# A change to a kernel

A Trainium2 kernel in raw Bass. Each change is traced through the code before it is run; then its result is given, and at the end why.

## The reference

~~~python
import numpy as np
import jax
import jax.numpy as jnp
def _softmax(x, axis=-1):
    return jax.nn.softmax(x, axis=axis)
def _gelu(x):
    return jax.nn.gelu(x, approximate=True)
def _silu(x):
    return jax.nn.silu(x)
def _sigmoid(x):
    return jax.nn.sigmoid(x)
def _layernorm(x, axis=-1, eps=1e-5):
    m = jnp.mean(x, axis=axis, keepdims=True)
    v = jnp.var(x, axis=axis, keepdims=True)
    return (x - m) / jnp.sqrt(v + eps)
def _scatter_add(tgt, idx, src, axis=0):
    return tgt.at[idx].add(src)
def _segment_sum(src, seg, n):
    return jax.ops.segment_sum(src, seg, n)
kernel_name = 'mk_adj_resnorm_d1_adj_512_8852c8'
def setup_inputs(seed: int = 0):
    np.random.seed(seed)
    _w = jnp.asarray
    def _rec_inputs():
        import jax
        import jax.numpy as jnp
        _gk = jax.random.key(seed)
        x = -0.000929 + 1 * jax.random.normal(jax.random.fold_in(_gk, 1), (8, 2048, 512), jnp.float32)
        _a = jax.random.bernoulli(jax.random.fold_in(_gk, 2), 0.0078125, (2048, 2048))
        adj = _a.astype(jnp.int32)
        return x, adj
    x, adj = _rec_inputs()
    def _L0_gnn_setup():
        import jax, jax.numpy as jnp
        import numpy as np
        B, K, DIN, DOUT = (32, 64, 512, 512)
        key = jax.random.key(seed)
        k1, k2, k3, k4 = jax.random.split(key, 4)
        x = jax.random.normal(k1, (B, K, DIN), dtype=jnp.float32)
        adj = jax.random.randint(k2, (K, K), 0, 2, dtype=jnp.int32)
        W = jax.random.normal(k3, (DOUT, 2 * DIN), dtype=jnp.float32) * 0.02
        b = jax.random.normal(k4, (DOUT,), dtype=jnp.float32) * 0.02
        return {'x': x, 'adj': adj, 'W': W, 'b': b}
    _L0_gnn_all = _L0_gnn_setup()
    _L0_gnn_in = {k: v for k, v in _L0_gnn_all.items() if k in ('W', 'b', )}
    del _L0_gnn_all
    return {
        "x": x,
        "adj": adj,
        "L0_gnn_W": _L0_gnn_in["W"],
        "L0_gnn_b": _L0_gnn_in["b"],
    }
def reference(x, adj, L0_gnn_W, L0_gnn_b):
    import jax
    import jax.numpy as jnp
    def _L0_gnn_ref(x, adj, W, b):
        import jax, jax.numpy as jnp
        import numpy as np
        B, K, DIN, DOUT = (32, 64, 512, 512)
        Din = x.shape[-1]
        Wi, Wj = (W[:, :Din], W[:, Din:])
        mi = jnp.einsum('bkd,od->bko', x, Wi)
        mj = jnp.einsum('bkd,od->bko', x, Wj)
        a = adj.astype(x.dtype)
        deg = a.sum(axis=1)
        out = deg[None, :, None] * (mi + b) + jnp.einsum('ij,bjo->bio', a, mj)
        return out
    x = _layernorm(x + _L0_gnn_ref(x, adj, L0_gnn_W, L0_gnn_b), axis=-1)
    return x
_drawn_inputs = setup_inputs
def setup_inputs(seed=0):
    import zlib
    import numpy as np
    out = dict(_drawn_inputs(seed))
    spreads = {}
    factors = {}
    for name, (base, spread) in spreads.items():
        noise = np.random.default_rng([zlib.crc32(name.encode()), seed]).standard_normal(out[name].shape)
        drawn = base * np.exp(spread * noise) if base else spread * noise
        out[name] = jnp.asarray(drawn.astype(out[name].dtype))
    for name, factor in factors.items():
        out[name] = (out[name] * factor).astype(out[name].dtype)
    return out
~~~

## The kernel

This version passes the check below.

~~~python
import concourse.bass as bass
from concourse import mybir
from contextlib import ExitStack
def bass_adj_resnorm(nc, x, xt, adjt, wt, b, out):
    fp32 = mybir.dt.float32
    fp32r = mybir.dt.float32r
    bf16 = mybir.dt.bfloat16
    i32 = mybir.dt.int32
    u32 = mybir.dt.uint32
    i8 = mybir.dt.int8
    ALU = mybir.AluOpType
    ACT = mybir.ActivationFunctionType
    AX = mybir.AxisListType
    NB, N, D = x.shape
    DO = wt.shape[2]
    P = 128
    NT = N // P
    DK = D // P
    IB = N // DO
    TPB = DO // P
    GT = 4
    AB = 4
    NG = NT // GT
    NP = NT // 2
    TILES = NB * NT
    WARM_UP = 28
    NATIVE = 2
    LN = 7
    EPS = 1e-5
    HI_BITS = 0xFFFFF000
    S = 4096.0
    x_tiles = x.rearrange("b (t p) d -> (b t) p d", p=P)
    out_tiles = out.rearrange("b (t p) d -> (b t) p d", p=P)
    ctx = ExitStack()
    with ctx:
        def sb(name, shape, dt):
            return ctx.enter_context(nc.sbuf_tensor(name, shape, dt))
        def pb(name):
            return ctx.enter_context(nc.psum_tensor(name, [P, 512], fp32))
        def sem(name):
            return ctx.enter_context(nc.semaphore(name))
        mi_dram = nc.dram_tensor("mi_dram", [TILES, P, DO], fp32, kind="Internal").ap()
        adjT8 = sb("adjT8", [P, NT, N], i8)
        adjT = [sb(f"adjT{s}", [P, NT, P], fp32r) for s in range(2)]
        mj_hi = sb("mj_hi", [P, NT, DO], fp32r)
        mj_lo = sb("mj_lo", [P, NT, DO], fp32r)
        W_hi = sb("W_hi", [P, 2 * DK, DO], fp32r)
        W_lo = sb("W_lo", [P, 2 * DK, DO], fp32r)
        W_df = sb("W_df", [P, 2 * DK, DO], fp32r)
        x_raw = [sb(f"x_raw{s}", [P, D], fp32) for s in range(2)]
        x_top = sb("x_top", [P, D], fp32)
        x_hi = [sb(f"x_hi{s}", [P, D], fp32r) for s in range(2)]
        x_lo = [sb(f"x_lo{s}", [P, D], fp32r) for s in range(2)]
        x_df = [sb(f"x_df{s}", [P, D], fp32r) for s in range(2)]
        cross = [sb(f"cross{h}", [P, DO], fp32) for h in range(2)]
        mj = sb("mj", [P, DO], fp32)
        mi = sb("mi", [P, DO], fp32)
        mi_in = [sb(f"mi_in{s}", [P, DO], fp32) for s in range(2)]
        r = [sb(f"r{s}", [P, D], fp32) for s in range(GT)]
        adj_in = [sb(f"adj_in{s}", [P, DO], i32) for s in range(AB)]
        deg_part = [sb(f"deg_part{s}", [P, DO], fp32r) for s in range(2)]
        bias = sb("bias", [P, DO], fp32)
        deg = sb("deg", [P, NT], fp32)
        ones = sb("ones", [P, 2], fp32r)
        warm = sb("warm", [P, P], bf16)
        stats = sb("stats", [P, 6], fp32)
        mean_var = sb("mean_var", [P, 2], fp32)
        var_eps = sb("var_eps", [P, 1], fp32)
        std = sb("std", [P, 1], fp32)
        inv0 = sb("inv0", [P, 1], fp32)
        newton = sb("newton", [P, 2], fp32)
        inv_std = sb("inv_std", [P, 1], fp32)
        main_ps = [pb(f"main_ps{h}") for h in range(2)]
        cross_ps = [pb(f"cross_ps{h}") for h in range(2)]
        agg_ps = [pb(f"agg_ps{s}") for s in range(2)]
        deg_ps = pb("deg_ps")
        w_stage = [r[0], r[1], r[2], r[3], mi_in[0], mi_in[1], x_top, mi]
        scratch = [adjT8[:, 2 * q:2 * q + 2, N // 2:N].bitcast(fp32) for q in range(NT // 2)]
        w_top = scratch
        x_first = [adj_in[2][:, :].bitcast(fp32), adj_in[3][:, :].bitcast(fp32)]
        def halves(ap):
            return ap.rearrange("p (a d) -> p a d", a=2)
        w_loaded = [sem(f"w_loaded{c}") for c in range(2 * DK)]
        w_top_ready = sem("w_top_ready")
        w_hi_ready = sem("w_hi_ready")
        w_lo_ready = sem("w_lo_ready")
        w_ready = sem("w_ready")
        x_first_loaded = [sem(f"x_first_loaded{s}") for s in range(NATIVE)]
        b_loaded = sem("b_loaded")
        x_loaded = [sem(f"x_loaded{s}") for s in range(2)]
        x_top_ready = sem("x_top_ready")
        x_rest_ready = sem("x_rest_ready")
        x_parts_ready = sem("x_parts_ready")
        x_df_ready = sem("x_df_ready")
        cross_done = sem("cross_done")
        cross_ready = sem("cross_ready")
        main_done = sem("main_done")
        mj_ready = sem("mj_ready")
        mj_hi_ready = sem("mj_hi_ready")
        mj_lo_ready = sem("mj_lo_ready")
        mi_ready = sem("mi_ready")
        mi_stored = sem("mi_stored")
        mi_loaded = [sem(f"mi_loaded{s}") for s in range(2)]
        r_loaded = [sem(f"r_loaded{s}") for s in range(GT)]
        adj_loaded = [sem(f"adj_loaded{s}") for s in range(AB)]
        adj_cast = sem("adj_cast")
        deg_part_ready = sem("deg_part_ready")
        deg_in_psum = sem("deg_in_psum")
        deg_ready = sem("deg_ready")
        adjT_ready = sem("adjT_ready")
        zeroed = sem("zeroed")
        mib_ready = sem("mib_ready")
        res_ready = sem("res_ready")
        agg_done = sem("agg_done")
        sum_ready = sem("sum_ready")
        ln_step = sem("ln_step")
        std_ready = sem("std_ready")
        norm_ready = sem("norm_ready")
        last_stored = sem("last_stored")
        out_stored = [sem(f"out_stored{s}") for s in range(GT)]
        block = ctx.enter_context(nc.Block())
        CHUNKS = IB * NT
        PROJ_CHUNKS = [0, 0, 2, 2, 2, 2, 2, 2, 2, 2, 2, 2, 2, 2, 2, 2]
        AGG_CHUNKS = [2, 3, 3, 3, 3, 3, 3, 4, 4, 4, 4, 0, 0, 0, 0, 0]
        def proj_chunks(t):
            first = sum(PROJ_CHUNKS[:t])
            return range(first, first + PROJ_CHUNKS[t])
        def agg_chunks(i):
            first = sum(PROJ_CHUNKS) + sum(AGG_CHUNKS[:i])
            return range(first, first + AGG_CHUNKS[i])
        def over_batches(eng, batch):
            batch(0)
            with eng.Fori(1, NB - 1) as bt:
                batch(bt)
            batch(NB - 1)
        def over_groups(eng, zero, final, group):
            if zero:
                for g in range(NG):
                    group(g)
            elif final:
                with eng.Fori(0, NG - 1) as g:
                    group(g)
                group(NG - 1)
            else:
                with eng.Fori(0, NG) as g:
                    group(g)
        def known(*v):
            return all(isinstance(a, int) for a in v)
        @block.sync
        def _(sp):
            def load_chunk(c):
                if c >= AB:
                    sp.wait_ge(adj_cast, c - AB + 1)
                    sp.wait_ge(deg_part_ready, c - AB + 1)
                sp.dma_start(adj_in[c % AB][:, :], adjt[c // NT, c % NT]).then_inc(adj_loaded[c % AB], 16)
            def store_mi(n):
                sp.wait_ge(mi_ready, n + 1)
                sp.dma_start(mi_dram[n], mi[:, :]).then_inc(mi_stored, 16)
            sp.dma_start(x_first[0], xt[0]).then_inc(x_first_loaded[0], 16)
            for c in range(DK + 1, 2 * DK):
                sp.dma_start(w_stage[c][:, :], wt[c]).then_inc(w_loaded[c], 16)
            sp.dma_start(x_first[1], xt[1]).then_inc(x_first_loaded[1], 16)
            for c in range(DK):
                sp.dma_start(w_stage[c][:, :], wt[c]).then_inc(w_loaded[c], 16)
            for s in range(2):
                sp.dma_start(x_raw[s][:, :], xt[NATIVE + s]).then_inc(x_loaded[s], 16)
            sp.dma_start(bias[:, :], b.partition_broadcast(P)).then_inc(b_loaded, 16)
            for c in range(2):
                load_chunk(c)
            for n in range(NATIVE):
                sp.wait_ge(main_done, NATIVE + n + 1)
                load_chunk(2 + n)
                store_mi(n)
            def load_mi(m, u):
                sp.dma_start(mi_in[u % 2][:, :], mi_dram[m]).then_inc(mi_loaded[u % 2], 16)
            def load_r(m, u):
                sp.dma_start(r[u][:, :], x_tiles[m]).then_inc(r_loaded[u], 16)
            def batch(bt):
                zero = known(bt) and bt == 0
                final = known(bt) and bt == NB - 1
                base = NT * bt
                def first_loads():
                    if zero:
                        sp.wait_ge(w_ready, 2 * DK)
                        sp.wait_ge(main_done, 2 * NATIVE)
                    sp.wait_ge(mi_stored, 16 * (base + 2))
                    for u in range(2):
                        load_mi(base + u, u)
                    for u in range(GT - 1):
                        if not zero:
                            sp.wait_ge(out_stored[u], 16 * NG * bt)
                        load_r(base + u, u)
                def proj(g):
                    for u in range(GT):
                        if zero and GT * g + u < NATIVE:
                            continue
                        if zero:
                            for c in proj_chunks(GT * g + u)[:-1]:
                                load_chunk(c + AB)
                        store_mi(base + GT * g + u)
                        if zero:
                            load_chunk(proj_chunks(GT * g + u)[-1] + AB)
                        if known(g) and g == NG - 1 and u == 1:
                            first_loads()
                over_groups(sp, zero, True, proj)
                def agg(g):
                    for u in range(GT):
                        i = GT * g + u
                        m = base + i
                        begin = known(g) and g == 0
                        ending = known(g) and g == NG - 1
                        if begin and u == 0:
                            sp.wait_ge(mi_stored, 16 * (base + NT))
                        if not (ending and u >= GT - 2):
                            sp.wait_ge(res_ready, m + 1)
                            load_mi(m + 2, u)
                        if not (ending and u >= 1):
                            if not (zero and begin and u == 0):
                                sp.wait_ge(out_stored[(u + 3) % GT], 16 * (NG * bt + g + (u + 3) // GT))
                            load_r(m + 3, (u + 3) % GT)
                        if zero:
                            for c in agg_chunks(i):
                                if c + AB < CHUNKS:
                                    load_chunk(c + AB)
                        sp.wait_ge(norm_ready, m + 1)
                        if final and ending and u == GT - 1:
                            sp.dma_start(out_tiles[m, :, 0:DO // 2], r[u][:, 0:DO // 2]).then_inc(out_stored[u], 16)
                        else:
                            sp.dma_start(out_tiles[m], r[u][:, :]).then_inc(out_stored[u], 16)
                agg(0)
                if zero:
                    for g in range(1, NG - 1):
                        agg(g)
                else:
                    with sp.Fori(1, NG - 1) as g:
                        agg(g)
                agg(NG - 1)
            over_batches(sp, batch)
            for u in range(GT):
                sp.wait_ge(out_stored[u], 16 * NG * NB)
        @block.gpsimd
        def _(pool):
            pool.memset(warm[:, :], 0.0).then_inc(zeroed, 1)
            pool.memset(ones[:, :].bitcast(fp32), 1.0).then_inc(zeroed, 1)
            def difference(n, s):
                pool.wait_ge(x_parts_ready, 2 * (n - NATIVE) + 2)
                pool.tensor_tensor(x_df[s][:, :], x_top[:, :], x_lo[s][:, :].bitcast(fp32),
                                   ALU.subtract).then_inc(x_df_ready, 1)
            def rest_of_mj(n, t):
                pool.wait_ge(mj_hi_ready, n + 1)
                pool.tensor_tensor(mj_lo[:, bass.ds(t, 1), :].rearrange("p t d -> p (t d)"), mj[:, :],
                                   mj_hi[:, bass.ds(t, 1), :].rearrange("p t d -> p (t d)").bitcast(fp32),
                                   ALU.subtract).then_inc(mj_lo_ready, 1)
            def add_bias(m, u, turn):
                pool.wait_ge(mi_loaded[u % 2], turn)
                pool.tensor_tensor(mi_in[u % 2][:, :], mi_in[u % 2][:, :], bias[:, :], ALU.add).then_inc(mib_ready, 1)
            difference(NATIVE, 0)
            def batch(bt):
                zero = known(bt) and bt == 0
                final = known(bt) and bt == NB - 1
                def proj(g):
                    for u in range(GT):
                        if zero and GT * g + u < NATIVE:
                            continue
                        n = NT * bt + GT * g + u
                        if not (final and known(g) and g == NG - 1 and u == GT - 1):
                            difference(n + 1, (u + 1) % 2)
                        rest_of_mj(n, GT * g + u)
                over_groups(pool, zero, final, proj)
                if zero:
                    pool.wait_ge(b_loaded, 16)
                with pool.Fori(0, NP) as k:
                    for u in range(2):
                        add_bias(NT * bt + 2 * k + u, u, 16 * (NP * bt + k + 1))
            over_batches(pool, batch)
        @block.tensor
        def _(pe):
            def project_native(n, h):
                into = main_ps[h] if n == 0 else cross_ps[h]
                if h == 0:
                    pe.wait_ge(x_first_loaded[n], 16)
                for k in range(DK):
                    c = (1 - h) * DK + k
                    if n == 0:
                        pe.wait_ge(w_loaded[c], 16)
                    last = nc.tensor.matmul(into[:, :], x_first[n][:, k * P:(k + 1) * P], w_stage[c][:, :],
                                            start=(k == 0), stop=(k == DK - 1))
                last.then_inc(main_done, 1)
            def project(n, s, h, first):
                half = 1 - h
                if first:
                    pe.wait_ge(w_ready, (h + 1) * DK)
                if h == 0:
                    pe.wait_ge(x_df_ready, n - NATIVE + 1)
                if first:
                    pe.wait_ge(mj_ready if h == 0 else mi_ready, NATIVE)
                else:
                    pe.wait_ge(cross_ready, 2 * (n - NATIVE) - 1 + h)
                for k in range(DK):
                    last = nc.tensor.matmul(cross_ps[h][:, :], x_df[s][:, k * P:(k + 1) * P],
                                            W_df[:, half * DK + k, :], start=(k == 0), stop=(k == DK - 1))
                last.then_inc(cross_done, 1)
                if first:
                    pe.wait_ge(w_hi_ready, (h + 1) * DK)
                    pe.wait_ge(w_lo_ready, (h + 1) * DK)
                pe.wait_ge(mj_ready if h == 0 else mi_ready, n)
                for k in range(DK):
                    nc.tensor.matmul(main_ps[h][:, :], x_hi[s][:, k * P:(k + 1) * P],
                                     W_hi[:, half * DK + k, :], start=(k == 0), stop=False)
                    last = nc.tensor.matmul(main_ps[h][:, :], x_lo[s][:, k * P:(k + 1) * P],
                                            W_lo[:, half * DK + k, :], start=False, stop=(k == DK - 1))
                last.then_inc(main_done, 1)
            def degrees(q):
                pe.wait_ge(deg_part_ready, NT * (q + 1))
                for t in range(TPB):
                    last = nc.tensor.matmul(deg_ps[:, 2 * t:2 * t + 2], deg_part[q % 2][:, t * P:(t + 1) * P], ones[:, :],
                                            start=True, stop=True)
                last.then_inc(deg_in_psum, 1)
            def aggregate(bt, i, s, first, wait_free):
                m = NT * bt + i
                if wait_free:
                    pe.wait_ge(sum_ready, m - 1)
                pe.wait_ge(adjT_ready, m + 1)
                if first:
                    pe.wait_ge(mj_lo_ready, NT * bt + NT - 1 - NATIVE)
                for j in range(NT):
                    if first and j == NT - 1:
                        pe.wait_ge(mj_lo_ready, NT * bt + NT - NATIVE)
                    for part in (mj_hi, mj_lo):
                        last = nc.tensor.matmul(agg_ps[s][:, :], adjT[s][:, j, :], part[:, j, :],
                                                start=(j == 0 and part is mj_hi),
                                                stop=(j == NT - 1 and part is mj_lo))
                last.then_inc(agg_done, 1)
            def batch(bt):
                zero = known(bt) and bt == 0
                final = known(bt) and bt == NB - 1
                def proj(g):
                    for u in range(GT):
                        if zero and GT * g + u < NATIVE:
                            continue
                        n = NT * bt + GT * g + u
                        for h in range(2):
                            project(n, u % 2, h, zero and GT * g + u == NATIVE)
                            if zero and g == 2 and u == 3 and h == 0:
                                degrees(0)
                over_groups(pe, zero, False, proj)
                if zero:
                    for i in range(NT):
                        if i == 3:
                            degrees(1)
                        if i == 7:
                            degrees(2)
                        if i == 11:
                            degrees(3)
                        aggregate(0, i, i % 2, i == 0, i >= 2)
                else:
                    for i in range(2):
                        aggregate(bt, i, i, i == 0, True)
                    with pe.Fori(1, NP) as k:
                        for i in range(2):
                            aggregate(bt, 2 * k + i, i, False, True)
            pe.wait_ge(zeroed, 2)
            with pe.Fori(0, WARM_UP // 4) as _:
                for _ in range(4):
                    nc.tensor.matmul(agg_ps[0][:, 0:P], warm[:, :], warm[:, :], start=True, stop=True)
            for h in range(2):
                for n in range(NATIVE):
                    project_native(n, h)
            over_batches(pe, batch)
        @block.scalar
        def _(act):
            def copy_w_hi(c, order):
                act.wait_ge(w_top_ready, order + 1)
                nc.scalar.activation(halves(W_hi[:, c, :]), w_top[order], ACT.Copy).then_inc(w_hi_ready, 1)
            def native_mj_hi(n):
                act.wait_ge(main_done, n + 1)
                nc.scalar.activation(mj_hi[:, n, :], (main_ps if n == 0 else cross_ps)[0][:, :],
                                     ACT.Copy).then_inc(mj_hi_ready, 1)
            def native_mi(n):
                act.wait_ge(main_done, NATIVE + n + 1)
                if n:
                    act.wait_ge(mi_stored, 16 * n)
                nc.scalar.activation(mi[:, :], (main_ps if n == 0 else cross_ps)[1][:, :],
                                     ACT.Copy).then_inc(mi_ready, 1)
            def parts(n, s):
                act.wait_ge(x_top_ready, n - NATIVE + 1)
                if not (known(n) and n < NATIVE + 2):
                    act.wait_ge(main_done, 2 * n - 2)
                nc.scalar.activation(x_hi[s][:, :], x_top[:, :], ACT.Copy).then_inc(x_parts_ready, 1)
                act.wait_ge(x_rest_ready, n - NATIVE + 1)
                nc.scalar.activation(x_lo[s][:, :], x_raw[s][:, :], ACT.Copy, scale=S).then_inc(x_parts_ready, 1)
            def load_x(n, s):
                act.wait_ge(x_parts_ready, 2 * (n - NATIVE) - 2)
                act.dma_start(x_raw[s][:, :], xt[n]).then_inc(x_loaded[s], 16)
            def take_cross(n, h):
                act.wait_ge(cross_done, 2 * (n - NATIVE) + 1 + h)
                act.wait_ge(mj_ready if h == 0 else mi_ready, n)
                nc.scalar.activation(cross[h][:, :], cross_ps[h][:, :], ACT.Copy).then_inc(cross_ready, 1)
            def top_of_mj(n, t):
                act.wait_ge(mj_ready, n + 1)
                nc.scalar.activation(mj_hi[:, bass.ds(t, 1), :].rearrange("p t d -> p (t d)"), mj[:, :],
                                     ACT.Copy).then_inc(mj_hi_ready, 1)
            def cast_chunk(c):
                s = c % AB
                act.wait_ge(adj_loaded[s], 16 * (c // AB + 1))
                q, j = c // NT, c % NT
                nc.scalar.activation(adjT8[:, j, q * DO:(q + 1) * DO], adj_in[s][:, :], ACT.Copy).then_inc(adj_cast, 1)
            def widen(i, s, chunks):
                if chunks is not None:
                    act.wait_ge(adj_cast, chunks)
                nc.scalar.activation(adjT[s][:, :, :], adjT8[:, :, bass.ds(i * P, P)], ACT.Copy).then_inc(adjT_ready, 1)
            def root(m):
                act.wait_ge(ln_step, LN * m + 3)
                nc.scalar.activation(std[:, :], var_eps[:, :], ACT.Sqrt).then_inc(std_ready, 1)
            act.dma_start(w_stage[DK][:, :], wt[DK]).then_inc(w_loaded[DK], 16)
            for order in range(DK):
                copy_w_hi(DK + order, order)
            native_mj_hi(0)
            copy_w_hi(0, DK)
            native_mj_hi(1)
            parts(NATIVE, 0)
            load_x(NATIVE + 2, 0)
            native_mi(0)
            for order in range(1, DK):
                copy_w_hi(order, DK + order)
            native_mi(1)
            def batch(bt):
                zero = known(bt) and bt == 0
                final = known(bt) and bt == NB - 1
                def proj(g):
                    last_group = known(g) and g == NG - 1
                    for u in range(GT):
                        t = GT * g + u
                        n = NT * bt + t
                        if zero and t < NATIVE:
                            continue
                        if not (final and last_group and u == GT - 1) and (zero or not (known(g) and t == 0)):
                            parts(n + 1, (u + 1) % 2)
                        take_cross(n, 0)
                        if not (final and last_group and u >= GT - 3):
                            load_x(n + 3, (u + 1) % 2)
                        if zero:
                            for c in proj_chunks(t)[:-1]:
                                cast_chunk(c)
                        take_cross(n, 1)
                        top_of_mj(n, t)
                        if zero:
                            cast_chunk(proj_chunks(t)[-1])
                        if last_group and u in (0, 2):
                            widen(u // 2, u // 2, NT if zero else None)
                if zero:
                    for g in range(NG):
                        proj(g)
                else:
                    proj(0)
                    with act.Fori(1, NG - 1) as g:
                        proj(g)
                    proj(NG - 1)
                if zero:
                    for i in range(NT):
                        for c in agg_chunks(i):
                            cast_chunk(c)
                        if i < NT - 2:
                            act.wait_ge(agg_done, i + 1)
                            widen(i + 2, i % 2, NT * ((i + 2) // TPB + 1))
                        if i == NT - 1:
                            parts(NT + 1, 1)
                        root(i)
                else:
                    with act.Fori(0, NP - 1) as k:
                        for i in range(2):
                            m = NT * bt + 2 * k + i
                            act.wait_ge(agg_done, m + 1)
                            widen(2 * k + i + 2, i, None)
                            root(m)
                    for i in range(2):
                        if i == 1 and not final:
                            parts(NT * bt + NT + 1, 1)
                        root(NT * bt + NT - 2 + i)
            over_batches(act, batch)
            act.wait_ge(norm_ready, TILES + 1)
            act.dma_start(out_tiles[TILES - 1, :, DO // 2:DO], r[GT - 1][:, DO // 2:DO]).then_inc(last_stored, 16)
            act.wait_ge(last_stored, 16)
        @block.vector
        def _(dve):
            def split_w(c, order):
                top = w_top[order]
                dve.wait_ge(w_loaded[c], 16)
                nc.vector.tensor_scalar(top.bitcast(u32), halves(w_stage[c][:, :]).bitcast(u32),
                                        HI_BITS, None, ALU.bitwise_and).then_inc(w_top_ready, 1)
                dve.wait_ge(w_top_ready, order + 1)
                nc.vector.tensor_tensor(halves(W_lo[:, c, :]), halves(w_stage[c][:, :]), top,
                                        ALU.subtract).then_inc(w_lo_ready, 1)
                dve.wait_ge(w_lo_ready, order + 1)
                nc.vector.scalar_tensor_tensor(halves(W_df[:, c, :]), top, 1.0 / S,
                                               halves(W_lo[:, c, :]).bitcast(fp32),
                                               ALU.mult, ALU.subtract).then_inc(w_ready, 1)
            def native_mj_lo(n):
                dve.wait_ge(main_done, n + 1)
                dve.wait_ge(mj_hi_ready, n + 1)
                nc.vector.tensor_tensor(mj_lo[:, n, :], (main_ps if n == 0 else cross_ps)[0][:, :],
                                        mj_hi[:, n, :].bitcast(fp32), ALU.subtract).then_inc(mj_ready, 1)
            def split_x(n, s, turn):
                dve.wait_ge(x_loaded[s], turn)
                if not (known(n) and n == NATIVE):
                    dve.wait_ge(x_parts_ready, 2 * (n - NATIVE))
                    dve.wait_ge(x_df_ready, n - NATIVE)
                nc.vector.tensor_scalar(x_top[:, :].bitcast(u32), x_raw[s][:, :].bitcast(u32),
                                        HI_BITS, None, ALU.bitwise_and).then_inc(x_top_ready, 1)
                dve.wait_ge(x_top_ready, n - NATIVE + 1)
                nc.vector.tensor_tensor(x_raw[s][:, :], x_raw[s][:, :], x_top[:, :],
                                        ALU.subtract).then_inc(x_rest_ready, 1)
            def combine_mj(n):
                dve.wait_ge(main_done, 2 * n + 1)
                dve.wait_ge(cross_ready, 2 * (n - NATIVE) + 1)
                if not (known(n) and n == NATIVE):
                    dve.wait_ge(mj_lo_ready, n - NATIVE)
                nc.vector.scalar_tensor_tensor(mj[:, :], main_ps[0][:, :], 1.0 + 1.0 / S, cross[0][:, :],
                                               ALU.mult, ALU.subtract).then_inc(mj_ready, 1)
            def combine_mi(n):
                dve.wait_ge(main_done, 2 * n + 2)
                dve.wait_ge(cross_ready, 2 * (n - NATIVE) + 2)
                dve.wait_ge(mi_stored, 16 * n)
                nc.vector.scalar_tensor_tensor(mi[:, :], main_ps[1][:, :], 1.0 + 1.0 / S, cross[1][:, :],
                                               ALU.mult, ALU.subtract).then_inc(mi_ready, 1)
            def count_chunk(c):
                s = c % AB
                dve.wait_ge(adj_loaded[s], 16 * (c // AB + 1))
                q = c // NT
                part = deg_part[q % 2]
                if c % NT == 0:
                    if q >= 2:
                        dve.wait_ge(deg_in_psum, q - 1)
                    nc.vector.tensor_copy(part[:, :], adj_in[s][:, :]).then_inc(deg_part_ready, 1)
                else:
                    dve.wait_ge(deg_part_ready, c)
                    nc.vector.tensor_tensor(part[:, :], part[:, :].bitcast(fp32), adj_in[s][:, :],
                                            ALU.add).then_inc(deg_part_ready, 1)
            def take_degrees(q):
                dve.wait_ge(deg_in_psum, q + 1)
                nc.vector.tensor_copy(deg[:, q * TPB:(q + 1) * TPB],
                                      deg_ps[:, 0:2 * TPB].rearrange("p (t c) -> p t c", c=2)[:, :, 0]
                                      ).then_inc(deg_ready, 1)
            def residual(m, i, u, turn):
                dve.wait_ge(mib_ready, m + 1)
                dve.wait_ge(r_loaded[u], turn)
                if known(m) and m < NT:
                    dve.wait_ge(deg_ready, m // TPB + 1)
                nc.vector.scalar_tensor_tensor(r[u][:, :], mi_in[u % 2][:, :], deg[:, bass.ds(i, 1)], r[u][:, :],
                                               ALU.mult, ALU.add).then_inc(res_ready, 1)
            def normalise(m, u, s, last_tile):
                dve.wait_ge(res_ready, m + 1)
                dve.wait_ge(agg_done, m + 1)
                nc.vector.tensor_tensor(r[u][:, :], agg_ps[s][:, :], r[u][:, :], ALU.add).then_inc(sum_ready, 1)
                dve.drain()
                nc.vector.bn_stats(stats[:, :], r[u][:, :]).then_inc(ln_step, 1)
                dve.drain()
                nc.vector.bn_aggr(mean_var[:, :], stats[:, :]).then_inc(ln_step, 1)
                dve.wait_ge(ln_step, LN * m + 2)
                nc.vector.tensor_scalar_add(var_eps[:, :], mean_var[:, 1:2], EPS).then_inc(ln_step, 1)
                dve.wait_ge(std_ready, m + 1)
                nc.vector.reciprocal(inv0[:, :], std[:, :]).then_inc(ln_step, 1)
                dve.wait_ge(ln_step, LN * m + 4)
                nc.vector.scalar_tensor_tensor(newton[:, 0:1], inv0[:, :], var_eps[:, :], inv0[:, :],
                                               ALU.mult, ALU.mult).then_inc(ln_step, 1)
                dve.wait_ge(ln_step, LN * m + 5)
                nc.vector.tensor_scalar(newton[:, 1:2], newton[:, 0:1], -0.5, 1.5,
                                        ALU.mult, ALU.add).then_inc(ln_step, 1)
                dve.wait_ge(ln_step, LN * m + 6)
                nc.vector.tensor_tensor(inv_std[:, :], inv0[:, :], newton[:, 1:2], ALU.mult).then_inc(ln_step, 1)
                dve.wait_ge(ln_step, LN * m + 7)
                for cols in ((slice(0, DO // 2), slice(DO // 2, DO)) if last_tile else (slice(0, DO),)):
                    nc.vector.tensor_scalar(r[u][:, cols], r[u][:, cols], mean_var[:, 0:1], inv_std[:, :],
                                            ALU.subtract, ALU.mult).then_inc(norm_ready, 1)
            for order in range(DK):
                split_w(DK + order, order)
            native_mj_lo(0)
            split_w(0, DK)
            native_mj_lo(1)
            split_x(NATIVE, 0, 16)
            for order in range(1, DK):
                split_w(order, DK + order)
            split_x(NATIVE + 1, 1, 16)
            def batch(bt):
                zero = known(bt) and bt == 0
                final = known(bt) and bt == NB - 1
                def proj(g):
                    for u in range(GT):
                        t = GT * g + u
                        n = NT * bt + t
                        if zero and t < NATIVE:
                            continue
                        combine_mj(n)
                        if not (final and known(g) and g == NG - 1 and u >= GT - 2):
                            split_x(n + 2, u % 2, 16 * (NP * bt + 2 * g + u // 2 + 1))
                        if zero:
                            for c in proj_chunks(t)[:-1]:
                                count_chunk(c)
                        combine_mi(n)
                        if zero:
                            count_chunk(proj_chunks(t)[-1])
                        if zero and g == 3 and u == 1:
                            take_degrees(0)
                over_groups(dve, zero, final, proj)
                base = NT * bt
                residual(base, 0, 0, 16 * (NG * bt + 1))
                def agg(g):
                    for u in range(GT):
                        i = GT * g + u
                        m = base + i
                        if zero:
                            for c in agg_chunks(i):
                                count_chunk(c)
                            if i == 3:
                                take_degrees(1)
                            if i == 7:
                                take_degrees(2)
                            if i == 11:
                                take_degrees(3)
                        ending = known(g) and g == NG - 1 and u == GT - 1
                        if not ending:
                            residual(m + 1, i + 1, (u + 1) % GT, 16 * (NG * bt + g + 1 + (u + 1) // GT))
                        normalise(m, u, u % 2, final and ending)
                if zero:
                    for g in range(NG):
                        agg(g)
                else:
                    with dve.Fori(0, NG - 1) as g:
                        agg(g)
                    agg(NG - 1)
            over_batches(dve, batch)
def kernel(**inputs):
    import numpy as _np
    import concourse.bacc as _bacc
    from concourse import mybir as _mybir
    from concourse.bass_utils import run_bass_kernel_spmd as _run
    x = _np.asarray(inputs["x"])
    adj = _np.asarray(inputs["adj"])
    w = _np.asarray(inputs["L0_gnn_W"])
    nb, n, d = x.shape
    do = w.shape[0]
    p = 128
    laid = {
        "x": x,
        "xt": x.reshape(nb * n // p, p, d // p, p).transpose(0, 3, 2, 1).reshape(nb * n // p, p, d),
        "adjt": adj.reshape(n // do, do, n // p, p).transpose(0, 2, 3, 1),
        "wt": w.reshape(do, 2 * d // p, p).transpose(1, 2, 0),
        "b": _np.asarray(inputs["L0_gnn_b"]),
    }
    nc = _bacc.Bacc("TRN2", target_bir_lowering=False, num_devices=1, dynamic_dma_scratch_size=4096)
    arrays, args = {}, []
    for name in ("x", "xt", "adjt", "wt", "b"):
        a = _np.ascontiguousarray(laid[name])
        arrays[f"in_{name}"] = a
        args.append(nc.dram_tensor(f"in_{name}", a.shape, _mybir.dt.from_np(a.dtype), kind="ExternalInput").ap())
    args.append(nc.dram_tensor("out_0", x.shape, _mybir.dt.float32, kind="ExternalOutput").ap())
    bass_adj_resnorm(nc, *args)
    r = _run(nc, [arrays], core_ids=[0])
    return r.results[0]["out_0"]
~~~

## The check

Each version is built for the chip and then run in the instruction-level simulator with its race detector on. The run must end, and the outputs must be finite and agree with the reference within bounds. A version can fail by a data race, a semaphore race, a deadlock, NaN or inf, wrong values, a read of memory that it has not written, or a refusal by the build. The simulator fills memory that was never written with NaN and refuses most reads of bytes that still belong to an earlier tile.

## Change 1, to the kernel above

~~~diff
--- before.py
+++ after.py
@@ -93,7 +93,7 @@
         x_parts_ready = sem("x_parts_ready")
         x_df_ready = sem("x_df_ready")
         cross_done = sem("cross_done")
-        cross_ready = sem("cross_ready")
+        cross_ready = [sem(f"cross_ready{h}") for h in range(2)]
         main_done = sem("main_done")
         mj_ready = sem("mj_ready")
         mj_hi_ready = sem("mj_hi_ready")
@@ -109,7 +109,6 @@
         deg_ready = sem("deg_ready")
         adjT_ready = sem("adjT_ready")
         zeroed = sem("zeroed")
-        mib_ready = sem("mib_ready")
         res_ready = sem("res_ready")
         agg_done = sem("agg_done")
         sum_ready = sem("sum_ready")
@@ -162,9 +161,9 @@
             sp.dma_start(x_first[1], xt[1]).then_inc(x_first_loaded[1], 16)
             for c in range(DK):
                 sp.dma_start(w_stage[c][:, :], wt[c]).then_inc(w_loaded[c], 16)
+            sp.dma_start(bias[:, :], b.partition_broadcast(P)).then_inc(b_loaded, 16)
             for s in range(2):
                 sp.dma_start(x_raw[s][:, :], xt[NATIVE + s]).then_inc(x_loaded[s], 16)
-            sp.dma_start(bias[:, :], b.partition_broadcast(P)).then_inc(b_loaded, 16)
             for c in range(2):
                 load_chunk(c)
             for n in range(NATIVE):
@@ -251,9 +250,6 @@
                 pool.tensor_tensor(mj_lo[:, bass.ds(t, 1), :].rearrange("p t d -> p (t d)"), mj[:, :],
                                    mj_hi[:, bass.ds(t, 1), :].rearrange("p t d -> p (t d)").bitcast(fp32),
                                    ALU.subtract).then_inc(mj_lo_ready, 1)
-            def add_bias(m, u, turn):
-                pool.wait_ge(mi_loaded[u % 2], turn)
-                pool.tensor_tensor(mi_in[u % 2][:, :], mi_in[u % 2][:, :], bias[:, :], ALU.add).then_inc(mib_ready, 1)
             difference(NATIVE, 0)
             def batch(bt):
                 zero = known(bt) and bt == 0
@@ -267,11 +263,6 @@
                             difference(n + 1, (u + 1) % 2)
                         rest_of_mj(n, GT * g + u)
                 over_groups(pool, zero, final, proj)
-                if zero:
-                    pool.wait_ge(b_loaded, 16)
-                with pool.Fori(0, NP) as k:
-                    for u in range(2):
-                        add_bias(NT * bt + 2 * k + u, u, 16 * (NP * bt + k + 1))
             over_batches(pool, batch)
         @block.tensor
         def _(pe):
@@ -295,7 +286,7 @@
                 if first:
                     pe.wait_ge(mj_ready if h == 0 else mi_ready, NATIVE)
                 else:
-                    pe.wait_ge(cross_ready, 2 * (n - NATIVE) - 1 + h)
+                    pe.wait_ge(cross_ready[h], n - NATIVE)
                 for k in range(DK):
                     last = nc.tensor.matmul(cross_ps[h][:, :], x_df[s][:, k * P:(k + 1) * P],
                                             W_df[:, half * DK + k, :], start=(k == 0), stop=(k == DK - 1))
@@ -376,12 +367,6 @@
                 act.wait_ge(main_done, n + 1)
                 nc.scalar.activation(mj_hi[:, n, :], (main_ps if n == 0 else cross_ps)[0][:, :],
                                      ACT.Copy).then_inc(mj_hi_ready, 1)
-            def native_mi(n):
-                act.wait_ge(main_done, NATIVE + n + 1)
-                if n:
-                    act.wait_ge(mi_stored, 16 * n)
-                nc.scalar.activation(mi[:, :], (main_ps if n == 0 else cross_ps)[1][:, :],
-                                     ACT.Copy).then_inc(mi_ready, 1)
             def parts(n, s):
                 act.wait_ge(x_top_ready, n - NATIVE + 1)
                 if not (known(n) and n < NATIVE + 2):
@@ -392,10 +377,10 @@
             def load_x(n, s):
                 act.wait_ge(x_parts_ready, 2 * (n - NATIVE) - 2)
                 act.dma_start(x_raw[s][:, :], xt[n]).then_inc(x_loaded[s], 16)
-            def take_cross(n, h):
-                act.wait_ge(cross_done, 2 * (n - NATIVE) + 1 + h)
-                act.wait_ge(mj_ready if h == 0 else mi_ready, n)
-                nc.scalar.activation(cross[h][:, :], cross_ps[h][:, :], ACT.Copy).then_inc(cross_ready, 1)
+            def take_cross(n):
+                act.wait_ge(cross_done, 2 * (n - NATIVE) + 1)
+                act.wait_ge(mj_ready, n)
+                nc.scalar.activation(cross[0][:, :], cross_ps[0][:, :], ACT.Copy).then_inc(cross_ready[0], 1)
             def top_of_mj(n, t):
                 act.wait_ge(mj_ready, n + 1)
                 nc.scalar.activation(mj_hi[:, bass.ds(t, 1), :].rearrange("p t d -> p (t d)"), mj[:, :],
@@ -420,10 +405,8 @@
             native_mj_hi(1)
             parts(NATIVE, 0)
             load_x(NATIVE + 2, 0)
-            native_mi(0)
             for order in range(1, DK):
                 copy_w_hi(order, DK + order)
-            native_mi(1)
             def batch(bt):
                 zero = known(bt) and bt == 0
                 final = known(bt) and bt == NB - 1
@@ -436,13 +419,12 @@
                             continue
                         if not (final and last_group and u == GT - 1) and (zero or not (known(g) and t == 0)):
                             parts(n + 1, (u + 1) % 2)
-                        take_cross(n, 0)
+                        take_cross(n)
                         if not (final and last_group and u >= GT - 3):
                             load_x(n + 3, (u + 1) % 2)
                         if zero:
                             for c in proj_chunks(t)[:-1]:
                                 cast_chunk(c)
-                        take_cross(n, 1)
                         top_of_mj(n, t)
                         if zero:
                             cast_chunk(proj_chunks(t)[-1])
@@ -512,14 +494,27 @@
                                         ALU.subtract).then_inc(x_rest_ready, 1)
             def combine_mj(n):
                 dve.wait_ge(main_done, 2 * n + 1)
-                dve.wait_ge(cross_ready, 2 * (n - NATIVE) + 1)
+                dve.wait_ge(cross_ready[0], n - NATIVE + 1)
                 if not (known(n) and n == NATIVE):
                     dve.wait_ge(mj_lo_ready, n - NATIVE)
                 nc.vector.scalar_tensor_tensor(mj[:, :], main_ps[0][:, :], 1.0 + 1.0 / S, cross[0][:, :],
                                                ALU.mult, ALU.subtract).then_inc(mj_ready, 1)
+            def native_mi(n):
+                if n == 0:
+                    dve.wait_ge(b_loaded, 16)
+                else:
+                    dve.wait_ge(mi_stored, 16 * n)
+                dve.wait_ge(main_done, NATIVE + n + 1)
+                nc.vector.tensor_tensor(mi[:, :], (main_ps if n == 0 else cross_ps)[1][:, :], bias[:, :],
+                                        ALU.add).then_inc(mi_ready, 1)
+            def take_cross_less_bias(n):
+                dve.wait_ge(cross_done, 2 * (n - NATIVE) + 2)
+                dve.wait_ge(mi_ready, n)
+                nc.vector.tensor_tensor(cross[1][:, :], cross_ps[1][:, :], bias[:, :],
+                                        ALU.subtract).then_inc(cross_ready[1], 1)
             def combine_mi(n):
                 dve.wait_ge(main_done, 2 * n + 2)
-                dve.wait_ge(cross_ready, 2 * (n - NATIVE) + 2)
+                dve.wait_ge(cross_ready[1], n - NATIVE + 1)
                 dve.wait_ge(mi_stored, 16 * n)
                 nc.vector.scalar_tensor_tensor(mi[:, :], main_ps[1][:, :], 1.0 + 1.0 / S, cross[1][:, :],
                                                ALU.mult, ALU.subtract).then_inc(mi_ready, 1)
@@ -541,8 +536,8 @@
                 nc.vector.tensor_copy(deg[:, q * TPB:(q + 1) * TPB],
                                       deg_ps[:, 0:2 * TPB].rearrange("p (t c) -> p t c", c=2)[:, :, 0]
                                       ).then_inc(deg_ready, 1)
-            def residual(m, i, u, turn):
-                dve.wait_ge(mib_ready, m + 1)
+            def residual(m, i, u, turn, mi_turn):
+                dve.wait_ge(mi_loaded[u % 2], mi_turn)
                 dve.wait_ge(r_loaded[u], turn)
                 if known(m) and m < NT:
                     dve.wait_ge(deg_ready, m // TPB + 1)
@@ -580,7 +575,9 @@
             split_x(NATIVE, 0, 16)
             for order in range(1, DK):
                 split_w(order, DK + order)
+            native_mi(0)
             split_x(NATIVE + 1, 1, 16)
+            native_mi(1)
             def batch(bt):
                 zero = known(bt) and bt == 0
                 final = known(bt) and bt == NB - 1
@@ -596,6 +593,7 @@
                         if zero:
                             for c in proj_chunks(t)[:-1]:
                                 count_chunk(c)
+                        take_cross_less_bias(n)
                         combine_mi(n)
                         if zero:
                             count_chunk(proj_chunks(t)[-1])
@@ -603,7 +601,7 @@
                             take_degrees(0)
                 over_groups(dve, zero, final, proj)
                 base = NT * bt
-                residual(base, 0, 0, 16 * (NG * bt + 1))
+                residual(base, 0, 0, 16 * (NG * bt + 1), 16 * (NP * bt + 1))
                 def agg(g):
                     for u in range(GT):
                         i = GT * g + u
@@ -619,7 +617,8 @@
                                 take_degrees(3)
                         ending = known(g) and g == NG - 1 and u == GT - 1
                         if not ending:
-                            residual(m + 1, i + 1, (u + 1) % GT, 16 * (NG * bt + g + 1 + (u + 1) // GT))
+                            residual(m + 1, i + 1, (u + 1) % GT, 16 * (NG * bt + g + 1 + (u + 1) // GT),
+                                     16 * (NP * bt + 2 * g + (u + 1) // 2 + 1))
                         normalise(m, u, u % 2, final and ending)
                 if zero:
                     for g in range(NG):
~~~

### Trace

1. Hunks in order (NT=16, NG=4, NP=8, GT=4, DK=4, NATIVE=2, n=0..127).
- `cross_ready` becomes two semaphores.
- `mib_ready` is removed.
- SP: the `bias` load (`b_loaded`) moves ahead of the `x_raw` loads.
- Pool: `add_bias` is removed (`mi_in`, `bias`).
- Pool: its loop and the `b_loaded` wait are removed.
- PE: `project` waits `cross_ready[h] >= n-2`.
- ACT: `native_mi` is removed.
- ACT: `take_cross` keeps only h=0.
- ACT: both `native_mi` calls are removed.
- ACT: `take_cross(n, 1)` is removed.
- DVE: `combine_mj` and `combine_mi` take new waits; `native_mi` and `take_cross_less_bias` are new (`mi`, `cross[1]`, `main_ps[1]`, `cross_ps[1]`, `bias`).
- DVE: `residual` waits `mi_loaded` directly.
- DVE: `native_mi(0)` and `native_mi(1)` are placed around `split_x(3)`.
- DVE: `take_cross_less_bias(n)` is called before `combine_mi(n)`.
- DVE: `mi_turn` is passed at two call sites.

2. Values. Is the bias added exactly once? Tiles 0 and 1 store `psum + bias`. For n>=2, `cross[1] = cross_ps[1] - bias`, so `mi = main*(1+1/S) - cross_ps[1] + bias`. `residual` forms `mi_in*deg + r`, which is `deg*(mi+b) + x`, and Pool no longer adds anything. `cross[0]` carries no bias, so `mj` is as before. Only the point of one fp32 rounding moves.

3. Operands. Each new `tensor_tensor` has one PSUM input, one SBUF input and an fp32 SBUF output, all [128, 512] from partition 0. The Trainium skill, "PSUM — Partial Sum Buffer", allows VectorE one tensor input from PSUM, and that limit is met. No buffer is added, and the semaphore count stays level: one added, one removed.

4. `bias`. The SP DMA writes it and raises `b_loaded` to 16. The first reader is `native_mi(0)`, behind `dve.wait_ge(b_loaded, 16)`. All other readers come later in the DVE stream, after that wait has passed.

5. `native_mi(0)` writes `mi`, which is also `w_stage[7]`. Are the weight readers finished? PE reads chunk 7 in `project_native(n, 0)`, raising `main_done` to 1 and 2. The wait is `main_done >= 3`, and the Trainium skill, "TensorE: Matmul & The Clock Gate", states that matmuls end in program order. DVE reads it in the first two instructions of `split_w(7, 3)`, whose completion is awaited by `w_top_ready >= 4` and `w_lo_ready >= 4`. Value 3 is also the completion of tile 0 into `main_ps[1]`, the bank being read.

6. `native_mi(1)` waits `mi_stored >= 16`, so the store of tile 0 has read `mi`, and `main_done >= 4` for `cross_ps[1]`. Can this cycle? SP passes `main_done >= 3`, issues `load_chunk(2)` with no wait (c < AB), and `store_mi(0)` needs `mi_ready >= 1` from `native_mi(0)`. Between the two calls, `split_x(3)` needs `x_parts_ready >= 2` and `x_df_ready >= 1`. ACT's `parts(2, 0)` and Pool's `difference(2, 0)` supply these from `split_x(2)` alone. The four native projections need only loads. PE's first `project(2, 0, 1)` waits `mi_ready >= 2` before writing `cross_ps[1]` and `main_ps[1]`, so both native reads are complete by then.

7. `cross_ready[h]` counts. After tile n is taken, each holds n-1.
- PE, n=3: waits 1, tile 2 evacuated. n=16: waits 14, tile 15. n=127: waits 125, tile 126.
- `combine_mj(n)` and `combine_mi(n)` wait n-1: 1 at n=2, 126 at n=127, the tile itself.

Each semaphore has a single incrementing engine, and increment n-1 depends on a PE group that itself waited for n-2. The wait in `combine_mi` matters: the Trainium skill, "VectorE: DVE Perf Modes", warns that a same-engine read after write is not safe without one. `dve.wait_ge(cross_ready[1], n - NATIVE + 1)` provides it.

8. `take_cross_less_bias(n)` waits `cross_done >= 2(n-2)+2`: 2 at n=2, 252 at n=127, the h=1 group of tile n. Is `cross[1]` still being read by `combine_mi(n-1)`? That instruction raises `mi_ready` to n, and `dve.wait_ge(mi_ready, n)` stands in front. ACT no longer touches `cross_ps[1]`, leaving the bank to PE and DVE, ordered both ways by `cross_done` and `cross_ready[1]`.

9. Progress in the projection loop, tile n=3.
- DVE: `combine_mj(3)` needs `main_done` 7 and ACT's `take_cross(3)`.
- ACT first runs `parts(4)`, needing `split_x(4)` (DVE trip n=2) and `main_done` 6.
- PE `project(3, 1, 1)` needs `cross_ready[1]` 1 and `mi_ready` 3, both from trip n=2.
- `combine_mi(3)` needs `mi_stored` 48. SP's `store_mi(2)` follows `load_chunk(4)`, which needs chunk 0 cast and counted, both in trip 2 ahead of the `mi` work.

Every dependency points to an earlier trip or an earlier position. At the batch edge, tile 16 needs `cross_ready[1]` 14 and `mi_ready` 16, issued on DVE before batch 0's aggregation.

10. Waits lost on ACT. With `native_mi` go `main_done` 3, 4 and `mi_stored` 16. What follows: `copy_w_hi` has `w_top_ready`; `parts(3, 1)` makes the first writes of `x_hi[1]`, `x_lo[1]`; `take_cross(2)` has its own waits. With `take_cross(n, 1)` go `cross_done` 2n-2 and `mi_ready` n.
- `top_of_mj` overwrites `mj_hi[:, t]` behind `mj_ready >= n+1`. That implies `main_done >= 2n+1`, later than the previous batch's aggregation matmuls, and `mj_lo_ready >= n-2` for Pool's read.
- `widen` at t=12 and t=14 overwrites `adjT` after `take_cross(n)` has seen `cross_done` of this batch, again later than those matmuls.
- `cast_chunk` reaches the `w_top` columns (1024 upward) only at c>=32, in aggregation, after PE's waits on `w_ready` and `w_hi_ready` have fed `agg_done`; chunk 32 is cast at i=2, behind `agg_done >= 2`.

11. Waits lost on Pool: `b_loaded` and `mi_loaded`. Next comes `difference(17, 1)`, waiting `x_parts_ready >= 32`; `parts(17)` waited `main_done >= 32`, so tile 15's reads of `x_df[1]` are done. `rest_of_mj(16, 0)` waits `mj_hi_ready >= 17`, which by step 10 follows the aggregation reads of `mj_lo`.

12. `mi_turn`. Slot s receives tiles with i%2 = s, eight per batch, so tile i is load 8·bt + i//2 + 1.
- bt=0, i=0: 16. g=0, u=0 (i=1, slot 1): 16. u=1 (i=2, slot 0): 32. u=3 (i=4, slot 0): 48.
- g=3, u=2 (i=15): 16·(8bt+8), which is 1024 at bt=7.

Could a later load fill the count? `load_mi(m + 2, u)` waits `res_ready >= m+1`, the completion of the reader of that slot. The `first_loads` of the next batch follow SP's `norm_ready` wait on tile 15, so one load per slot is in flight.

13. No step found an unordered access, a cycle or a wrong count. The riskiest new access is `native_mi(0)` writing `mi` over weight chunk 7, closed by `dve.wait_ge(main_done, NATIVE + n + 1)` together with the `w_lo_ready` wait in `split_w`. DVE's loops gain a few register-valued waits, whose allocation cannot be counted from the printed lines. The version is expected to pass.

Verdict before the run: it passes the check (chance of passing: 90 in 100).

### Result

The version passed the check. It also gave the right result on a Trainium2 chip.

## Why change 1 passed

A near version failed with a data race:

~~~text
RaceCondition: Single-core race (core 0)
WRITE(cross1) without proper synchronization with prior op READ(cross1) which is DVE instruction #1840, but this WRITE is only synchronized with DVE instructions through #1839.
Prior Instruction I-5522 : DVE TensorScalarPtr wait:S[mi_stored]>=2000 out=[dt.float32@mi_set:[[512, 128], [1, 512]]] in=[dt.float32@main_ps1_set:[[512, 128], [1, 512]], 1.000244140625, dt.float32@cross1_set:[[512, 128], [1, 512]]] op0=AluOpType.mult reverse0=False op1=AluOpType.subtract reverse1=False apply_transpose=False is_tensor_scalar_addr=False is_scalar_tensor_tensor=True is_tensor_tensor_scan=False negate_second_output=False  update:S[mi_ready]++1
[cut]
~~~

From that version to this one:

~~~diff
--- before.py
+++ after.py
@@ -510,4 +510,5 @@
             def take_cross_less_bias(n):
                 dve.wait_ge(cross_done, 2 * (n - NATIVE) + 2)
+                dve.wait_ge(mi_ready, n)
                 nc.vector.tensor_tensor(cross[1][:, :], cross_ps[1][:, :], bias[:, :],
                                         ALU.subtract).then_inc(cross_ready[1], 1)
~~~

The change moves the write of `cross[1]` onto VectorE, the engine that also reads it in `combine_mi`. `take_cross_less_bias(n)` overwrites the buffer that `combine_mi(n-1)` read one trip earlier.

The deciding rule comes from the message: the race detector does not accept program order on DVE as ordering a write after an earlier read, and asks for a wait on the reader's completion. `dve.wait_ge(mi_ready, n)` is that wait. The two `native_mi` calls bring `mi_ready` to 2, and `combine_mi(k)` brings it to k+1, so the value n means `combine_mi(n-1)` has finished.

The near version lacks this line. Its message names the reader, I-5522: inputs `main_ps1` and `cross1`, output `mi`, `update:S[mi_ready]++1`, `wait:S[mi_stored]>=2000`. Since 2000 = 16·125, this is `combine_mi(125)`. The writer is cut from the message, but `take_cross_less_bias` is the only writer of `cross[1]`, and its next call after `combine_mi(125)` is the one for tile 126, whose wait would be `mi_ready >= 126`. In earlier trips `split_x(n + 2, ...)` stands between the two, and its wait on its own `x_top_ready` covers the reader; the last two trips skip `split_x`. Its remaining wait, on `cross_done`, did not cover DVE #1840; synchronization reached only #1839.

In the original kernel ScalarE wrote `cross[1]`, behind `act.wait_ge(mj_ready if h == 0 else mi_ready, n)`. The change carried that wait across.

The page cited in step 7 measures stale data for a same-engine read after write. For a write after read it does not say, and no run of the near version on a chip is shown.

The trace in hindsight. Step 8 decided it: it asked whether `combine_mi(n-1)` still reads `cross[1]` and closed on `dve.wait_ge(mi_ready, n)`, the line whose absence gives the near version's race. Step 13 ranked `native_mi(0)` over weight chunk 7 as the riskiest access instead.

Step 10 is false in "chunk 32 is cast at i=2, behind `agg_done >= 2`": the projection casts chunks 0 to 27, i=0 casts 28 and 29, and i=1 casts 30 to 32, so chunk 32 is cast at i=1, behind `agg_done >= 1`. That wait still follows PE's waits on `w_ready` and `w_hi_ready`, so the step's conclusion stands. The other counts recompute: 252 at n=127, 125 and 126 for `cross_ready[h]`, 1024 for `mi_turn`.

The doubt in step 13 about register allocation for the added waits, which rested on unprinted builder behaviour, is settled by the successful build.

To carry over. When a change moves a buffer's writer onto the engine that also reads it, keep the wait on the previous reader's completion semaphore: in raw Bass the race detector reported a same-engine write after read on DVE once that wait was absent.
